# A change to a kernel

A Trainium2 kernel in Tile for eight cores. Each change is traced through the code before it is run; then its result is given, and at the end why.

## The inputs

From the reference program:

~~~python
kernel_name = 'mk_seq_postln_d2_jaxref_r8_812db2'
~~~

The reference program's inputs, by name, type and shape, before any split over the cores:

~~~text
L0_attn_x: bfloat16 [4, 512, 512]
L0_attn_wq: bfloat16 [512, 4096]
L0_attn_wk: bfloat16 [512, 1024]
L0_attn_wv: bfloat16 [512, 1024]
L0_attn_wo: bfloat16 [4096, 512]
L0_ffn_w12: bfloat16 [1024, 512]
L0_ffn_b12: bfloat16 [1024]
L0_ffn_w3: bfloat16 [512, 512]
L0_ffn_b3: bfloat16 [512]
L1_attn_w_attn: bfloat16 [512, 1536]
L1_attn_b_attn: bfloat16 [1536]
L1_attn_w_proj: bfloat16 [512, 512]
L1_attn_b_proj: bfloat16 [512]
L1_ffn_w12: bfloat16 [1024, 512]
L1_ffn_b12: bfloat16 [1024]
L1_ffn_w3: bfloat16 [512, 512]
L1_ffn_b3: bfloat16 [512]
~~~

## The kernel

This version passes the check below.

~~~python
import math
import ml_dtypes
import numpy as np
import concourse.bass as bass
import concourse.tile as tile
from concourse import mybir
from concourse.libnrt import (
    TRN2_NUM_CORES_PER_NODE,
    PhysicalAddress,
    get_dma_mask_from_physical,
    logical_to_physical_core_id,
)
BF = mybir.dt.bfloat16
F32 = mybir.dt.float32
ACTF = mybir.ActivationFunctionType
OP = mybir.AluOpType
PE, ACT, DVE, POOL, SP = (
    mybir.EngineType.PE,
    mybir.EngineType.Activation,
    mybir.EngineType.DVE,
    mybir.EngineType.Pool,
    mybir.EngineType.SP,
)
EPS = 1e-5
C8 = ("core_a", "core_b", "hbm")
def input_shard_spec():
    spec = {"L0_attn_x": (("core_a", "core_b"), None, None), "L0_attn_wo": ("hbm", None)}
    for n in "qkv":
        spec[f"L0_attn_w{n}"] = (None, "hbm")
    for l in range(2):
        spec[f"L{l}_ffn_w12"] = (C8, None)
        spec[f"L{l}_ffn_w3"] = (C8, None)
    return spec
def _consts():
    half = 64
    inv = 10000.0 ** (-np.arange(half, dtype=np.float64) / half)
    pos = np.arange(512, dtype=np.float64)
    ang = pos[None, :] * inv[:, None]
    cos = np.tile(np.cos(ang), (2, 1))
    sin = np.tile(np.sin(ang), (2, 1))
    i = np.arange(128)
    low = (i[:, None] <= i[None, :]).astype(np.float64)
    upp = (i[:, None] > i[None, :]).astype(np.float64)
    slopes = (2.0 ** (-0.25)) ** np.arange(1, 33, dtype=np.float64)
    def wtab(delta):
        return np.exp(slopes[None, :] * (i[:, None] + delta - 64.0))
    bf, fp = [], []
    off = {}
    for par in range(2):
        sg = np.concatenate([sin[:64], -sin[64:]], 0)
        parts = [
            ("ident", np.eye(128)), ("cos", cos), ("sin", sg),
            ("low", low), ("upp", upp),
            ("w0", wtab(0)), ("w3", wtab(-384 if par == 0 else -128)),
            ("w4", wtab(-256)), ("w5", wtab(-128)),
        ]
        o = 0
        for n, a in parts:
            off[n] = (o, a.shape[1])
            o += a.shape[1]
        bf.append(np.concatenate([a for _, a in parts], 1))
        vm = np.zeros((128, 4))
        for v in range(4):
            vm[:, v] = ((i % 64) // 16 == v) / 16.0
        fparts = [("vm", vm), ("sa", np.full((128, 1), 1.0 - par)), ("sb", np.full((128, 1), float(par))),
                  ("mhalf", np.full((128, 1), -0.5))]
        o = 0
        for n, a in fparts:
            off[n] = (o, a.shape[1])
            o += a.shape[1]
        fp.append(np.concatenate([a for _, a in fparts], 1))
    return (np.stack(bf).astype(np.float32).astype(ml_dtypes.bfloat16),
            np.stack(fp).astype(np.float32), off)
def kernel(tc: tile.TileContext, ins: dict, outs: list) -> None:
    nc = tc.nc
    out = outs[0]
    cbf, cfp, off = _consts()
    cbf_d = nc.inline_tensor(cbf, name="cbf")
    cfp_d = nc.inline_tensor(cfp, name="cfp")
    NB, NF = cbf.shape[2], cfp.shape[2]
    pid = nc.partition_id()
    par = pid % 2
    from contextlib import ExitStack
    with ExitStack() as ctx:
        sb = ctx.enter_context(tc.tile_pool(name="sb", bufs=1))
        wk2 = ctx.enter_context(tc.tile_pool(name="wk2", bufs=2))
        ps_cm = tc.tile_pool(name="ps", bufs=2, space=bass.MemoryType.PSUM)
        ps = ps_cm.__enter__()
        l0w = ctx.enter_context(tc.tile_pool(name="l0w", bufs=1))
        l0_cm = tc.tile_pool(name="l0", bufs=2)
        l0 = l0_cm.__enter__()
        l0a_cm = tc.tile_pool(name="l0a", bufs=1)
        l0a = l0a_cm.__enter__()
        x = ins["L0_attn_x"]
        xs = sb.tile([128, 4, 512], BF, name="xs")
        cb = sb.tile([128, NB], BF, name="cb")
        cf = sb.tile([128, NF], F32, name="cf")
        def cst(n):
            o, w = off[n]
            return (cf if n in ("vm", "sa", "sb", "mhalf") else cb)[:, o:o + w]
        c1 = off["cos"][0]
        c2 = off["low"][0]
        wk = l0a.tile([128, 4, 512], BF, name="wk")
        wv = l0a.tile([128, 4, 512], BF, name="wv")
        wq = [l0a.tile([128, 4, 512], BF, name=f"wq{g}") for g in range(4)]
        wo = l0w.tile([128, 16, 512], BF, name="wo")
        nc.scalar.dma_start(out=cb[:, 0:c1], in_=cbf_d[0, :, 0:c1])
        for j in range(2):
            (nc.sync, nc.scalar)[j].dma_start(out=xs[:, 2 * j:2 * j + 2, :],
                                              in_=x[0, j * 256:(j + 1) * 256, :].rearrange("(a i) c -> i a c", a=2))
        nc.sync.dma_start(out=wk[:], in_=ins["L0_attn_wk"].rearrange("(k i) c -> i k c", i=128))
        nc.scalar.dma_start(out=cb[:, c1:c2], in_=cbf_d[0, :, c1:c2])
        nc.sync.dma_start(out=wq[0][:], in_=ins["L0_attn_wq"][:, 0:512].rearrange("(k i) c -> i k c", i=128))
        nc.sync.dma_start(out=wv[:], in_=ins["L0_attn_wv"].rearrange("(k i) c -> i k c", i=128))
        for g in range(1, 4):
            nc.sync.dma_start(out=wq[g][:], in_=ins["L0_attn_wq"][:, g * 512:(g + 1) * 512].rearrange("(k i) c -> i k c", i=128))
        nc.scalar.dma_start(out=cb[:, c2:NB], in_=cbf_d[bass.ds(par, 1), :, c2:NB].rearrange("a p n -> (a p) n"))
        nc.scalar.dma_start(out=cf[:], in_=cfp_d[bass.ds(par, 1), :, :].rearrange("a p n -> (a p) n"))
        xo = sb.tile([128, 2, 512], BF, name="xo")
        for i in range(2):
            nc.scalar.dma_start(out=xo[:, i, :], in_=x[0, bass.ds((384 - par * 128) if i else par * 128, 128), :])
        ident = cst("ident")
        wn = l0a.tile([128, 2, 2, 512], BF, name="wn")
        for l in range(2):
            nc.sync.dma_start(out=wn[:, l, 0, :], in_=ins[f"L{l}_ffn_w12"][:, :])
            nc.sync.dma_start(out=wn[0:64, l, 1, :], in_=ins[f"L{l}_ffn_w3"][:, :])
        nc.sync.dma_start(out=wo[:], in_=ins["L0_attn_wo"].rearrange("(h d) c -> d h c", d=128))
        brow = sb.tile([128, 4, 1024], BF, name="brow")
        nc.gpsimd.memset(brow[:], 0.0)
        onesrow = sb.tile([128, 128], BF, name="onesrow")
        nc.gpsimd.memset(onesrow[:], 1.0)
        wap = sb.tile([128, 4, 2048], BF, name="wap")
        bqk = sb.tile([128, 4], BF, name="bqk")
        bqkf = sb.tile([128, 4], F32, name="bqkf")
        for l in range(2):
            nc.sync.dma_start(out=brow[0:1, l, :], in_=ins[f"L{l}_ffn_b12"][None, :])
            nc.sync.dma_start(out=brow[0:1, 2, l * 512:(l + 1) * 512], in_=ins[f"L{l}_ffn_b3"][None, :])
        nc.sync.dma_start(out=wap[:, :, 0:1536], in_=ins["L1_attn_w_attn"].rearrange("(k i) c -> i k c", i=128))
        with nc.allow_non_contiguous_dma(reason="bias columns"):
            nc.sync.dma_start(out=bqk[:], in_=ins["L1_attn_b_attn"][0:512].rearrange("(t i) -> i t", i=128))
        nc.sync.dma_start(out=brow[0:1, 3, 0:512], in_=ins["L1_attn_b_attn"][1024:1536][None, :])
        nc.sync.dma_start(out=brow[0:1, 3, 512:1024], in_=ins["L1_attn_b_proj"][None, :])
        nc.sync.dma_start(out=wap[:, :, 1536:2048], in_=ins["L1_attn_w_proj"].rearrange("(k i) c -> i k c", i=128))
        nc.gpsimd.tensor_copy(bqkf[:], bqk[:])
        x1 = sb.tile([128, 2, 512], BF, name="x1")
        x2 = sb.tile([128, 2, 512], BF, name="x2")
        x3 = sb.tile([128, 2, 512], BF, name="x3")
        x4 = sb.tile([128, 2, 512], BF, name="x4")
        wsh = sb.tile([128, 2, 768], BF, name="wsh")
        wall = sb.tile([128, 8, 1536], BF, name="wall")
        def mm(o, a, b, start, stop, **kw):
            return nc.tensor.matmul(o, a, b, start=start, stop=stop, **kw)
        def ln_stats(psum):
            st = wk2.tile([128, 6], F32, name="lnst")
            mv = wk2.tile([128, 2], F32, name="lnmv")
            rs = wk2.tile([128, 1], F32, name="lnrs")
            nc.vector.bn_stats(st[:], psum)
            nc.vector.bn_aggr(mv[:], st[:])
            nc.gpsimd.tensor_scalar(rs[:], mv[:, 1:2], EPS, None, op0=OP.add)
            nc.gpsimd.tensor_tensor(rs[:], rs[:], cst("mhalf"), op=OP.pow)
            return psum, mv, rs
        def ln_apply(h, dst):
            psum, mv, rs = h
            nc.vector.tensor_scalar(dst, psum, mv[:, 0:1], rs[:], op0=OP.subtract, op1=OP.mult)
        NODE = TRN2_NUM_CORES_PER_NODE
        def phys(node4):
            return [logical_to_physical_core_id(lg, node4, trn_type="TRN2") for lg in range(NODE)]
        same = phys(0) == phys(1)
        def arms(engines):
            for arm in tc.SwitchCoreId(engines, n=NODE if same else 4 * NODE):
                table = phys(arm.node_id_4 & 1)
                me = arm.pa.phys
                lg = table.index(me)
                yield lg % 8, me, table[lg - lg % 8:lg - lg % 8 + 8]
        def pair_exchange(pieces, outs_):
            with tc.collective(replica_groups=[list(range(8))], shared_outs=outs_, sems=1, alternate_barrier_sems=True) as cc:
                for r, me, chip in arms([POOL]):
                    to = chip[r ^ 1]
                    mask = get_dma_mask_from_physical(me, to)
                    assert bin(mask).count("1") == 16, hex(mask)
                    pa = PhysicalAddress.from_phys(to)
                    cc.remote_dma_fused([bass.RemoteDMATransfer(dma_engine_mask=mask, pieces=[
                        ([a], [bass.Dst(d, rid=pa.rid, pnc=pa.pnc, write_sem=cc.sems[0].sem)]) for a, d in pieces(r)])])
                cc.wait_inc(cc.sems[0], 16, acquire=outs_)
        part = sb.tile([128, 4, 512], BF, name="part")
        rx = sb.tile([128, 2, 512], BF, name="rx")
        xT = l0a.tile([128, 4, 512], BF, name="xT")
        for j in range(4):
            tp = ps.tile([128, 4, 128], BF, name="pj")
            for k in range(4):
                nc.tensor.transpose(tp[:, k, :], xs[:, j, k * 128:(k + 1) * 128], ident)
            (nc.vector.tensor_copy if j % 2 == 0 else nc.scalar.copy)(xT[:, :, j * 128:(j + 1) * 128], tp[:])
        v1 = l0w.tile([128, 4, 4, 129], BF, name="v1")
        nc.gpsimd.memset(v1[:, :, :, 128], 1.0)
        at = l0w.tile([128, 4, 4, 4, 128], BF, name="at")
        kr = l0w.tile([128, 4, 512], BF, name="kr")
        qr = [l0w.tile([128, 4, 512], BF, name=f"qr{g}") for g in range(4)]
        def rope(ps_, dst, pool):
            c, s = cst("cos"), cst("sin")
            qb_ = l0.tile([128, 512], BF, name="rq")
            u = l0.tile([128, 512], BF, name="ru")
            w = l0.tile([128, 512], BF, name="rw_")
            nc.scalar.copy(qb_[:], ps_)
            nc.vector.tensor_tensor(u[:], qb_[:], c, op=OP.mult)
            nc.vector.tensor_tensor(w[64:128], qb_[0:64], s[0:64], op=OP.mult)
            nc.vector.tensor_tensor(w[0:64], qb_[64:128], s[64:128], op=OP.mult)
            (nc.gpsimd if pool else nc.vector).tensor_tensor(dst, u[:], w[:], op=OP.add)
        def proj_k(g):
            pk = ps.tile([128, 512], F32, name="pj")
            for k in range(4):
                mm(pk[:], wk[:, k, g * 128:(g + 1) * 128], xT[:, k, :], k == 0, k == 3)
            rope(pk[:], kr[:, g, :], g > 0)
        def proj_q(g, hi):
            pq = ps.tile([128, 512], F32, name="pj")
            for k in range(4):
                mm(pq[:], wq[g][:, k, hi * 128:(hi + 1) * 128], xT[:, k, :], k == 0, k == 3)
            rope(pq[:], qr[g][:, hi, :], g > 0 and hi == 2)
        def proj_v(j):
            pvv = ps.tile([128, 512], F32, name="pj")
            for k in range(4):
                mm(pvv[:], xT[:, k, j * 128:(j + 1) * 128], wv[:, k, :], k == 0, k == 3)
            nc.scalar.copy(v1[:, j, :, 0:128], pvv[:].rearrange("i (v d) -> i v d", v=4))
        def share(l):
            tp = ps.tile([128, 768], BF, name="pj")
            for k in range(4):
                nc.tensor.transpose(tp[:, k * 128:(k + 1) * 128], wn[:, l, 0, k * 128:(k + 1) * 128], ident)
            for k in range(4):
                nc.tensor.transpose(tp[:, 512 + k * 64:512 + (k + 1) * 64], wn[0:64, l, 1, k * 128:(k + 1) * 128], ident[0:64, 0:64])
            nc.vector.tensor_copy(wsh[:, l, :], tp[:])
        def gather_ffn():
            with tc.collective(replica_groups=[list(range(8))], shared_outs=[wall[:]], sems=1, alternate_barrier_sems=True) as cc:
                inc = cc.remote_dma_broadcast_einops(wall[:], wsh[:].rearrange("p l c -> p (l c)"),
                                                     remote_sem=cc.sems[0], repeat="R p f -> S p R f")
                cc.wait_inc(cc.sems[0], inc, acquire=[wall[:]])
        ptd, and_ = {}, {}
        def scores(g, b):
            for i, j in enumerate([b] if b == 0 else [b, b - 1]):
                s = ps.tile([128, 4, 128], F32, name="s")
                mm(s[:], kr[:, g, j * 128:(j + 1) * 128], qr[g][:, :, b * 128:(b + 1) * 128], True, True)
                pt = l0.tile([128, 4, 128], BF, name=f"pt{i}", bufs=3)
                nc.scalar.activation(pt[:], s[:], ACTF.Exp, scale=128.0 ** -0.5)
                nc.gpsimd.affine_select(pt[:], pt[:], pattern=[[0, 4], [-1 if i else 1, 128]],
                                        compare_op=OP.is_gt if i else OP.is_ge, fill=0.0, base=0,
                                        channel_multiplier=1 if i else -1)
                ptd[g, b, j] = pt
        def pv(g, b):
            keys = [b] if b == 0 else [b, b - 1]
            an = and_[g, b] = l0.tile([128, 4, 128], BF, name="an")
            for gp in range(2):
                po = ps.tile([128, 2, 129], F32, name="po", bufs=3)
                for gi in range(2):
                    for i, j in enumerate(keys):
                        mm(po[:, gi, :], ptd[g, b, j][:, gp * 2 + gi, :], v1[:, j, g, :], i == 0, i == len(keys) - 1)
                rc = l0.tile([128, 2], F32, name="rc")
                nc.vector.reciprocal(rc[:], po[:, :, 128])
                nc.vector.tensor_tensor(an[:, gp * 2:gp * 2 + 2, :], po[:, :, 0:128], rc[:, :, None].to_broadcast((128, 2, 128)), op=OP.mult)
        def att(g, b):
            tr = ps.tile([128, 4, 128], BF, name="tr", bufs=1)
            for c in range(4):
                nc.tensor.transpose(tr[:, c, :], and_[g, b][:, c, :], ident)
            nc.scalar.copy(at[:, b, g, :, :], tr[:])
        ORDER = (1, 0, 2, 3)
        acc = {}
        def wo_mm(b, lo, hi):
            if lo == 0:
                acc[b] = ps.tile([128, 512], F32, name="pj")
            for h in range(lo, hi):
                mm(acc[b][:], at[:, b, h // 4, h % 4, :], wo[:, h, :], h == 0, h == 15)
            if hi == 16:
                nc.scalar.copy(part[:, b, :], acc[b][:])
        def wo_exchange(i):
            blks = ORDER[2 * i:2 * i + 2]
            pair_exchange(lambda r: [(part[:, blks[r % 2], :], rx[:, i, :])], [rx[:, i, :]])
        steps = [(g, b) for g in range(4) for b in ORDER]
        fill = {}
        for g in range(3):
            n = 4 * g
            fill[n] = [lambda g=g: proj_q(g + 1, 1)]
            fill[n + 1] = [lambda g=g: proj_q(g + 1, 2), lambda g=g: proj_q(g + 1, 3)]
            fill[n + 2] = [lambda g=g: proj_k(g + 2)] if g < 2 else []
            fill[n + 3] = [lambda g=g: proj_q(g + 2, 0)] if g < 2 else []
        fill[6] += [lambda: share(0)]
        fill[7] += [lambda: share(1), gather_ffn]
        fill[10] = [lambda: wo_mm(1, 0, 4)]
        fill[11] = [lambda: wo_mm(1, 4, 8)]
        fill[12] = [lambda: wo_mm(1, 8, 12)]
        fill[13] = [lambda: wo_mm(0, 0, 6)]
        fill[14] = [lambda: wo_mm(0, 6, 9)]
        fill[15] = [lambda: wo_mm(1, 12, 16), lambda: wo_mm(0, 9, 12)]
        with tc.manual_schedule(engines={PE, ACT, DVE}):
            proj_k(0)
            for hi in range(4):
                proj_q(0, hi)
            for j in range(2):
                proj_v(j)
            scores(*steps[0])
            proj_k(1)
            for j in range(2, 4):
                proj_v(j)
            proj_q(1, 0)
            for n, st in enumerate(steps):
                if n + 1 < 16:
                    scores(*steps[n + 1])
                for f in fill[n]:
                    f()
                pv(*st)
                if n:
                    att(*steps[n - 1])
            att(*steps[15])
            wo_mm(0, 12, 16)
        wo_exchange(0)
        l0a_cm.__exit__(None, None, None)
        l0_cm.__exit__(None, None, None)
        l1 = ctx.enter_context(tc.tile_pool(name="l1", bufs=1, reuse_waits="tile"))
        wk3 = ctx.enter_context(tc.tile_pool(name="wk3", bufs=2, reuse_waits="tile"))
        def trans(src, name, pool, pname, act):
            tp = pool.tile([128, 4, 128], BF, name=pname)
            for k in range(4):
                nc.tensor.transpose(tp[:, k, :], src[:, k * 128:(k + 1) * 128], ident)
            d = wk3.tile([128, 4, 128], BF, name=name)
            if act:
                nc.scalar.copy(d[:], tp[:])
            else:
                nc.vector.tensor_copy(d[:], tp[:])
            return d
        def norm1(i):
            y = ps.tile([128, 512], F32, name="s") if i == 0 else pso.tile([128, 512], F32, name="o")
            own = part[:, bass.ds(par if i == 0 else 3 - par, 1), :]
            mm(y[:], ident, xo[:, i, :], True, False)
            mm(y[:], ident, own.rearrange("p a c -> p (a c)"), False, False)
            mm(y[:], ident, rx[:, i, :], False, True)
            return ln_stats(y[:])
        def ffn_h(l, u, xt, ms=range(4), hu=None):
            if hu is None:
                hu = psh.tile([128, 4, 128], F32, name="h")
            for m in ms:
                for k in range(4):
                    mm(hu[:, m, :], wall[:, u * 4 + m, l * 768 + k * 128:l * 768 + (k + 1) * 128], xt[:, k, :], k == 0, False)
                mm(hu[:, m, :], brow[:, l, (u * 4 + m) * 128:(u * 4 + m + 1) * 128], onesrow[:], False, True)
            return hu
        def flat(ap):
            return ap.rearrange("i t q -> i (t q)")
        def ffn_g(h0):
            th = wk3.tile([128, 512], BF, name="th")
            g = wk3.tile([128, 512], BF, name="g")
            nc.scalar.activation(th[:], flat(h0[:]), ACTF.Tanh, scale=0.5)
            nc.vector.scalar_tensor_tensor(g[:], th[:], 1.0, flat(h0[:]), op0=OP.add, op1=OP.mult)
            return g
        def ffn_x4(g, h1):
            x4T = wk3.tile([128, 4, 128], BF, name="x4T")
            nc.vector.scalar_tensor_tensor(flat(x4T[:]), g[:], 0.5, flat(h1[:]), op0=OP.mult, op1=OP.mult)
            return x4T
        def residual(xin, brow_):
            o = pso.tile([128, 512], F32, name="o")
            mm(o[:], ident, xin, True, False)
            mm(o[:], onesrow[:], brow_, False, False)
            return o
        def ffn_o(l, o, x4T):
            for m in range(4):
                mm(o[:], x4T[:, m, :], wall[:, :, l * 768 + 512 + m * 64:l * 768 + 512 + (m + 1) * 64], False, m == 3)
            return ln_stats(o[:])
        kT = l1.tile([128, 2, 4, 128], BF, name="kT")
        vt = l1.tile([128, 2, 512], BF, name="vt")
        rk = l1.tile([128, 2, 4, 128], BF, name="rk")
        rv = l1.tile([128, 2, 512], BF, name="rv")
        qb = l1.tile([128, 2, 4, 128], BF, name="qb")
        qm = l1.tile([128, 2, 4, 4, 128], BF, name="qm")
        qX = l1.tile([128, 4, 4, 128], BF, name="qX")
        def proj_qk(u, xt):
            pp = psh.tile([128, 4, 128], F32, name="h")
            for t in range(4):
                for k in range(4):
                    mm(pp[:, t, :], wap[:, k, u * 512 + t * 128:u * 512 + (t + 1) * 128], xt[:, k, :], k == 0, k == 3)
            return pp
        def qkv(b, xt, before_q=None):
            pk = proj_qk(1, xt)
            nc.scalar.copy(kT[:, b, :, :], pk[:])
            pv_ = pso.tile([128, 512], F32, name="o")
            mm(pv_[:], onesrow[:], brow[:, 3, 0:512], True, False)
            for k in range(4):
                mm(pv_[:], xt[:, k, :], wap[:, k, 1024:1536], False, k == 3)
            nc.scalar.copy(vt[:, b, :], pv_[:])
            if before_q:
                before_q()
            pq = proj_qk(0, xt)
            nc.vector.tensor_tensor(qb[:, b, :, :], pq[:], bqkf[:][:, :, None].to_broadcast((128, 4, 128)), op=OP.add)
            for v in range(4):
                vm = cst("vm")[:, v:v + 1]
                if v == 3 and b == 0:
                    nc.scalar.activation(qm[:, b, :, v, :], qb[:, b, :, :], ACTF.Copy, scale=vm)
                else:
                    nc.vector.tensor_scalar(qm[:, b, :, v, :], qb[:, b, :, :], vm, None, op0=OP.mult)
        def weighted(i, vsrc, wn_, eng):
            w = l1.tile([128, 32, 18], BF, name=f"vw{i}")
            wc = cst(wn_)
            nc.gpsimd.memset(w[:, :, 17], 1.0)
            nc.gpsimd.tensor_copy(w[:, :, 16], wc)
            eng.tensor_tensor(w[:, :, 0:16], vsrc.rearrange("i (h d) -> i h d", d=16),
                              wc[:, :, None].to_broadcast((128, 32, 16)), op=OP.mult)
            return w
        def l1_scores(t, q, ksrc, mask):
            s = pss.tile([128, 2, 4, 128], F32, name="s")
            for r in range(2):
                mm(s[:, r, :, :], ksrc[r * 64:(r + 1) * 64, t, :], q[r * 64:(r + 1) * 64], True, True)
            pt = wk3.tile([128, 2, 4, 128], BF, name="pt", bufs=3)
            nc.scalar.activation(pt[:], s[:], ACTF.Exp)
            if mask:
                nc.vector.tensor_tensor(pt[:, 0], pt[:, 0], cst("low")[:, None, :].to_broadcast((128, 4, 128)), op=OP.mult)
                nc.gpsimd.affine_select(pt[:, 1], pt[:, 1], pattern=[[0, 4], [1, 128]], compare_op=OP.is_ge, fill=0.0, base=0, channel_multiplier=-1)
            return pt
        def l1_pv(av, t, pt, vw, first, last):
            for hh in range(8):
                mm(av[:, hh, :], pt[:, hh // 4, hh % 4, :], vw[:, t * 8 + hh, :], first and hh == 0, last, skip_group_check=True)
        ao = l1.tile([128, 2, 512], BF, name="ao")
        oF = l1.tile([128, 4, 8, 18], F32, name="oF")
        oX = l1.tile([128, 4, 8, 18], F32, name="oX")
        oC = l1.tile([128, 2, 4, 8, 18], F32, name="oC")
        def finish(b, t, base):
            oc = oC[:, b, t]
            nc.vector.scalar_tensor_tensor(oc.rearrange("i h d -> i (h d)"), oX[:, t].rearrange("i h d -> i (h d)"), cst(("sb", "sa")[b]),
                                           base.rearrange("i h d -> i (h d)"), op0=OP.mult, op1=OP.add)
            rw = wk3.tile([128, 8], F32, name="rw")
            nc.vector.reciprocal(rw[:], oc[:, :, 16])
            nc.vector.tensor_tensor(ao[:, b, t * 128:(t + 1) * 128].rearrange("i (h d) -> i h d", d=16),
                                    oc[:, :, 0:16], rw[:, :, None].to_broadcast((128, 8, 16)), op=OP.mult)
        def proj(o, aT):
            for k in range(4):
                mm(o[:], aT[:, k, :], wap[:, k, 1536:2048], False, k == 3)
            return ln_stats(o[:])
        def warm(dst, n, cols=512):
            for _ in range(n):
                mm(dst[:, 0:cols], ident, cst("cos")[:, 0:cols], True, True)
        with tc.manual_schedule(engines={PE, ACT, DVE}):
            wo_mm(2, 0, 16)
            ln = norm1(0)
            wo_mm(3, 0, 10)
            ln_apply(ln, x1[:, 0, :])
            xtF = trans(x1[:, 0, :], "xt", ps, "s", True)
            wo_mm(3, 10, 16)
        wo_exchange(1)
        ps_cm.__exit__(None, None, None)
        pss = ctx.enter_context(tc.tile_pool(name="pss", bufs=2, space=bass.MemoryType.PSUM, reuse_waits="tile"))
        psh = ctx.enter_context(tc.tile_pool(name="psh", bufs=2, space=bass.MemoryType.PSUM, reuse_waits="tile"))
        pso = ctx.enter_context(tc.tile_pool(name="pso", bufs=2, space=bass.MemoryType.PSUM, reuse_waits="tile"))
        with tc.manual_schedule(engines={PE, ACT, DVE}):
            h0 = ffn_h(0, 0, xtF)
            gF = ffn_g(h0)
            h1 = ffn_h(0, 1, xtF)
            lnL = norm1(1)
            x4F = ffn_x4(gF, h1)
            o = residual(x1[:, 0, :], brow[:, 2, 0:512])
            ln_apply(lnL, x1[:, 1, :])
            lnF = ffn_o(0, o, x4F)
            xtL = trans(x1[:, 1, :], "xt", pso, "o", True)
            h0 = ffn_h(0, 0, xtL)
            ln_apply(lnF, x2[:, 0, :])
            gL = ffn_g(h0)
            h1 = ffn_h(0, 1, xtL)
            xtF = trans(x2[:, 0, :], "xt2", pso, "o", True)
            x4L = ffn_x4(gL, h1)
            o = residual(x1[:, 1, :], brow[:, 2, 0:512])
            lnL = ffn_o(0, o, x4L)
            qkv(0, xtF, lambda: ln_apply(lnL, x2[:, 1, :]))
        pair_exchange(lambda r: [(flat(kT[:, 0, :, :]), flat(rk[:, 0, :, :])), (vt[:, 0, :], rv[:, 0, :])], [rk[:, 0], rv[:, 0]])
        with tc.manual_schedule(engines={PE, ACT, DVE}):
            xtL = trans(x2[:, 1, :], "xt2", pso, "o", True)
            vwF = weighted(0, vt[:, 0, :], "w0", nc.vector)
            pts = [l1_scores(0, qm[:, 0, 0], kT[:, 0], True)]
            qkv(1, xtL)
            for t in range(1, 4):
                pts.append(l1_scores(t, qm[:, 0, t], kT[:, 0], True))
                av = pso.tile([128, 8, 18], F32, name="o")
                l1_pv(av, t - 1, pts[t - 1], vwF, True, True)
                nc.vector.tensor_copy(oF[:, t - 1], av[:])
        pair_exchange(lambda r: [(flat(kT[:, r % 2, :, :]), flat(rk[:, 1, :, :])), (vt[:, r % 2, :], rv[:, 1, :])], [rk[:, 1], rv[:, 1]])
        with tc.manual_schedule(engines={PE, ACT, DVE}):
            vw2 = weighted(2, vt[:, 0, :], "w3", nc.gpsimd)
            vw3 = weighted(3, rv[:, 0, :], "w4", nc.gpsimd)
            vwL = weighted(1, vt[:, 1, :], "w0", nc.gpsimd)
            for t in range(4):
                nc.vector.tensor_copy(qX[:, t], qm[:, bass.ds(1 - par, 1), t].rearrange("i a v q -> i (a v) q"))
            vwX = weighted(4, rv[:, 1, :], "w5", nc.vector)
            jobs = [(0, 3, None)]
            jobs += [("X", t, l) for t, l in zip(range(4), range(4))]
            jobs += [(n, t, None) for t in range(4) for n in (2, 3, 1)]
            st = {}
            def tail(k):
                kind, t, _ = jobs[k]
                if kind == "X":
                    nc.vector.tensor_copy(oX[:, t], st["av"][:])
                    finish(0, t, oF[:, t])
                elif kind == 0:
                    nc.vector.tensor_copy(oF[:, 3], st["av"][:])
                elif kind == 1:
                    finish(1, t, st["av"])
            def c_trans():
                st["aT"] = trans(ao[:, 0, :], "aT", psh, "h", False)
            def c_proj():
                st["o"] = psh.tile([128, 512], F32, name="h")
                mm(st["o"][:], ident, x2[:, 0, :], True, False)
                mm(st["o"][:], onesrow[:], brow[:, 3, 512:1024], False, False)
                st["ln"] = proj(st["o"], st["aT"])
            def c_ln():
                ln_apply(st["ln"], x3[:, 0, :])
            def c_trans2():
                st["xt"] = trans(x3[:, 0, :], "xt", psh, "h", False)
            def c_h(u, ms):
                st["h", u] = ffn_h(1, u, st["xt"], ms, st.get(("h", u)))
            def c_g():
                st["g"] = ffn_g(st["h", 0])
            def c_x4():
                st["x4"] = ffn_x4(st["g"], st["h", 1])
            def c_o():
                st["o"] = psh.tile([128, 512], F32, name="h")
                mm(st["o"][:], ident, x3[:, 0, :], True, False)
                mm(st["o"][:], onesrow[:], brow[:, 2, 512:1024], False, False)
                st["ln"] = ffn_o(1, st["o"], st["x4"])
            def c_out():
                ln_apply(st["ln"], x4[:, 0, :])
            extra = {6: [c_trans], 7: [c_proj], 10: [c_ln], 11: [c_trans2], 12: [lambda: c_h(0, (0, 1))],
                     13: [lambda: c_h(0, (2, 3)), c_g], 14: [lambda: c_h(1, (0, 1))], 15: [lambda: c_h(1, (2, 3)), c_x4]}
            pending = pts[3]
            def sc(k):
                kind, t, _ = jobs[k]
                if kind == "X":
                    return l1_scores(t, qX[:, t], rk[:, 1], False)
                return l1_scores(t, qm[:, 1, t], {1: kT[:, 1], 2: kT[:, 0], 3: rk[:, 0]}[kind], kind == 1)
            for k, (kind, t, _) in enumerate(jobs):
                nxt = sc(k + 1) if k + 1 < len(jobs) else None
                for f in extra.get(k, []):
                    f()
                if kind in (0, "X", 2):
                    st["av"] = pso.tile([128, 8, 18], F32, name="o")
                l1_pv(st["av"], t, pending, {0: vwF, "X": vwX, 1: vwL, 2: vw2, 3: vw3}[kind], kind in (0, "X", 2), kind in (0, "X", 1))
                tail(k)
                pending = nxt
            c_o()
            aT = trans(ao[:, 1, :], "aT", pso, "o", False)
            o = residual(x2[:, 1, :], brow[:, 3, 512:1024])
            lnL = proj(o, aT)
            c_out()
            ln_apply(lnL, x3[:, 1, :])
            xt = trans(x3[:, 1, :], "xt", pso, "o", False)
            h0 = ffn_h(1, 0, xt)
            g = ffn_g(h0)
            h1 = ffn_h(1, 1, xt)
            x4L = ffn_x4(g, h1)
            o = residual(x3[:, 1, :], brow[:, 2, 512:1024])
            ln_apply(ffn_o(1, o, x4L), x4[:, 1, :])
        ev0 = l1.tile([128, 8, 512], BF, name="ev0")
        every = [ev0, wap[:].rearrange("p k c -> p (k c)")[:, 0:4096].rearrange("p (r c) -> p r c", r=8)]
        for b in range(2):
            with tc.collective(replica_groups=[list(range(8))], shared_outs=[every[b][:]], sems=1, alternate_barrier_sems=True) as cc:
                for r, me, chip in arms([POOL, SP, ACT]):
                    if r == 0:
                        n = sum(bin(get_dma_mask_from_physical(chip[q], me)).count("1") for q in range(1, 8))
                        nc.sync.dma_start(out=out[0, (0, 3)[b] * 128:(0, 3)[b] * 128 + 128, :], in_=x4[:, b, :])
                        cc.wait_entry_barrier(synchronizes=[every[b][:]])
                        cc.wait_inc(cc.sems[0], n, acquire=[every[b][:]])
                        ov = out.rearrange("q (k p) c -> p q k c", p=128)
                        ev = every[b][:].rearrange("p (q s) c -> p q s c", s=2)
                        nc.scalar.dma_start(out=ov[:, :, (1, 2)[b], :], in_=ev[:, :, 1, :])
                        nc.sync.dma_start(out=ov[:, 1:4, (0, 3)[b], :], in_=ev[:, 1:4, 0, :])
                    else:
                        pa = PhysicalAddress.from_phys(chip[0])
                        cc.remote_dma_fused([bass.RemoteDMATransfer(
                            dma_engine_mask=get_dma_mask_from_physical(me, chip[0]), src=x4[:, b, :],
                            dst=bass.Dst(every[b][:, r, :], rid=pa.rid, pnc=pa.pnc, write_sem=cc.sems[0].sem))])
~~~

## The check

Each version is built for the chip and then run in the instruction-level simulator with its race detector on. The run must end, and the outputs must be finite and agree with the reference within bounds. A version can fail by a data race, a semaphore race, a deadlock, NaN or inf, wrong values, a read of memory that it has not written, or a refusal by the build. The simulator fills memory that was never written with NaN and refuses most reads of bytes that still belong to an earlier tile. Tile gives a tile its slot at its first write; tiles of one tag take their slots in the order in which the code first writes them, while other ready work may be reordered; a deadlock over slots is found when the kernel is built.

## Change 1, to the kernel above

~~~diff
--- before.py
+++ after.py
@@ -182,7 +182,7 @@
                     cc.remote_dma_fused([bass.RemoteDMATransfer(dma_engine_mask=mask, pieces=[
                         ([a], [bass.Dst(d, rid=pa.rid, pnc=pa.pnc, write_sem=cc.sems[0].sem)]) for a, d in pieces(r)])])
                 cc.wait_inc(cc.sems[0], 16, acquire=outs_)
-        part = sb.tile([128, 4, 512], BF, name="part")
+        part = sb.tile([128, 2, 512], BF, name="part")
         rx = sb.tile([128, 2, 512], BF, name="rx")
         xT = l0a.tile([128, 4, 512], BF, name="xT")
         for j in range(4):
@@ -192,7 +192,7 @@
             (nc.vector.tensor_copy if j % 2 == 0 else nc.scalar.copy)(xT[:, :, j * 128:(j + 1) * 128], tp[:])
         v1 = l0w.tile([128, 4, 4, 129], BF, name="v1")
         nc.gpsimd.memset(v1[:, :, :, 128], 1.0)
-        at = l0w.tile([128, 4, 4, 4, 128], BF, name="at")
+        at = [l0w.tile([128, 4, 4, 128], BF, name=f"at{g}") for g in range(4)]
         kr = l0w.tile([128, 4, 512], BF, name="kr")
         qr = [l0w.tile([128, 4, 512], BF, name=f"qr{g}") for g in range(4)]
         def rope(ps_, dst, pool):
@@ -258,19 +258,24 @@
             tr = ps.tile([128, 4, 128], BF, name="tr", bufs=1)
             for c in range(4):
                 nc.tensor.transpose(tr[:, c, :], and_[g, b][:, c, :], ident)
-            nc.scalar.copy(at[:, b, g, :, :], tr[:])
+            nc.scalar.copy(at[g][:, b, :, :], tr[:])
         ORDER = (1, 0, 2, 3)
+        mine = (par, 3 - par)
+        theirs = (1 - par, 2 + par)
         acc = {}
-        def wo_mm(b, lo, hi):
+        def wo_mm(own, i, lo, hi, name="pj"):
             if lo == 0:
-                acc[b] = ps.tile([128, 512], F32, name="pj")
+                acc[bool(own), i] = ps.tile([128, 512], F32, name=name) if name != "po" else ps.tile([128, 512], F32, name="po", bufs=3)
+                if own:
+                    mm(acc[bool(own), i][:], ident, xo[:, i, :], True, False)
+            blk = (mine if own else theirs)[i]
             for h in range(lo, hi):
-                mm(acc[b][:], at[:, b, h // 4, h % 4, :], wo[:, h, :], h == 0, h == 15)
-            if hi == 16:
-                nc.scalar.copy(part[:, b, :], acc[b][:])
+                mm(acc[bool(own), i][:], at[h // 4][:, bass.ds(blk, 1), h % 4, :].rearrange("p a q -> p (a q)"), wo[:, h, :],
+                   h == 0 and not own, h == 15 and not own)
+            if hi == 16 and not own:
+                nc.scalar.copy(part[:, i, :], acc[bool(own), i][:])
         def wo_exchange(i):
-            blks = ORDER[2 * i:2 * i + 2]
-            pair_exchange(lambda r: [(part[:, blks[r % 2], :], rx[:, i, :])], [rx[:, i, :]])
+            pair_exchange(lambda r: [(part[:, i, :], rx[:, i, :])], [rx[:, i, :]])
         steps = [(g, b) for g in range(4) for b in ORDER]
         fill = {}
         for g in range(3):
@@ -281,12 +286,12 @@
             fill[n + 3] = [lambda g=g: proj_q(g + 2, 0)] if g < 2 else []
         fill[6] += [lambda: share(0)]
         fill[7] += [lambda: share(1), gather_ffn]
-        fill[10] = [lambda: wo_mm(1, 0, 4)]
-        fill[11] = [lambda: wo_mm(1, 4, 8)]
-        fill[12] = [lambda: wo_mm(1, 8, 12)]
-        fill[13] = [lambda: wo_mm(0, 0, 6)]
-        fill[14] = [lambda: wo_mm(0, 6, 9)]
-        fill[15] = [lambda: wo_mm(1, 12, 16), lambda: wo_mm(0, 9, 12)]
+        fill[10] = [lambda: wo_mm(0, 0, 0, 4)]
+        fill[11] = [lambda: wo_mm(0, 0, 4, 8)]
+        fill[12] = [lambda: wo_mm(0, 0, 8, 12)]
+        fill[13] = [lambda: wo_mm(1, 0, 0, 6)]
+        fill[14] = [lambda: wo_mm(1, 0, 6, 9)]
+        fill[15] = [lambda: wo_mm(1, 0, 9, 12)]
         with tc.manual_schedule(engines={PE, ACT, DVE}):
             proj_k(0)
             for hi in range(4):
@@ -307,7 +312,7 @@
                 if n:
                     att(*steps[n - 1])
             att(*steps[15])
-            wo_mm(0, 12, 16)
+            wo_mm(0, 0, 12, 16)
         wo_exchange(0)
         l0a_cm.__exit__(None, None, None)
         l0_cm.__exit__(None, None, None)
@@ -324,10 +329,7 @@
                 nc.vector.tensor_copy(d[:], tp[:])
             return d
         def norm1(i):
-            y = ps.tile([128, 512], F32, name="s") if i == 0 else pso.tile([128, 512], F32, name="o")
-            own = part[:, bass.ds(par if i == 0 else 3 - par, 1), :]
-            mm(y[:], ident, xo[:, i, :], True, False)
-            mm(y[:], ident, own.rearrange("p a c -> p (a c)"), False, False)
+            y = acc[True, i]
             mm(y[:], ident, rx[:, i, :], False, True)
             return ln_stats(y[:])
         def ffn_h(l, u, xt, ms=range(4), hu=None):
@@ -431,13 +433,16 @@
             for _ in range(n):
                 mm(dst[:, 0:cols], ident, cst("cos")[:, 0:cols], True, True)
         with tc.manual_schedule(engines={PE, ACT, DVE}):
-            wo_mm(2, 0, 16)
+            wo_mm(1, 0, 12, 16)
+            wo_mm(0, 1, 0, 10)
             ln = norm1(0)
-            wo_mm(3, 0, 10)
+            wo_mm(0, 1, 10, 16)
+        wo_exchange(1)
+        with tc.manual_schedule(engines={PE, ACT, DVE}):
+            wo_mm(1, 1, 0, 4, "po")
             ln_apply(ln, x1[:, 0, :])
             xtF = trans(x1[:, 0, :], "xt", ps, "s", True)
-            wo_mm(3, 10, 16)
-        wo_exchange(1)
+            wo_mm(1, 1, 4, 16)
         ps_cm.__exit__(None, None, None)
         pss = ctx.enter_context(tc.tile_pool(name="pss", bufs=2, space=bass.MemoryType.PSUM, reuse_waits="tile"))
         psh = ctx.enter_context(tc.tile_pool(name="psh", bufs=2, space=bass.MemoryType.PSUM, reuse_waits="tile"))
~~~

### Trace

1. The diff, hunk by hunk.
 - `part` goes from 4 to 2 blocks (SBUF, bf16).
 - `at` is split into four tiles `at0..at3` of [128,4,4,128].
 - `att` writes `at[g][:, b]`.
 - `wo_mm` takes (own, i, lo, hi, name). It reads `at` through `bass.ds(blk, 1)`, and the own accumulation starts with `xo` and stays in PSUM.
 - `wo_exchange` sends `part[:, i, :]`.
 - `fill[10..15]` and the closing call change arguments.
 - `norm1` takes `acc[True, i]` instead of a new tile.
 - The block after exchange 0 is split in two around `wo_exchange(1)`, and `acc[True, 1]` uses tag `po` of pool `ps`. Then `ps_cm.__exit__` runs.

2. Do the block indices match the partner's? For par 0, `mine` = (0,3) and `theirs` = (1,2). For par 1, `mine` = (1,2) and `theirs` = (0,3). Core 0 sends block 1 and then 2, which are core 1's own blocks in the same order. The old `ORDER[2*i:2*i+2][r%2]` sent the same ones. `xo` holds rows par*128 and 384-par*128, that is, blocks par and 3-par. The indices agree.

3. Space: `part` loses 2 KiB per partition, and four `at` tiles of 4 KiB equal the old 16 KiB. No growth.

4. Is every block of `at` written before a dynamic read? At trip n the fills precede `att(*steps[n - 1])`, so fill n sees attention up to step n-2.
 - Fill 10 reads at[0], steps 0–3: written.
 - Fill 11 reads at[1], steps 4–7: written.
 - Fill 12 reads at[2] while step 11, (2,3), is not yet written. The register index is 1-par, however, so only block 0 or 1 is touched, from steps 9 and 8. Both are written by trip 10.
 - Fill 13 reads heads 0–5, fill 14 heads 6–8, fill 15 heads 9–11, all for block par: written.
 - `wo_mm(0, 0, 12, 16)` follows the last `att`.
 
 The later ACT write of at[2] block 3 does not touch the blocks that fill 12 reads, so it makes no cycle.

5. Operand form: `at[..][:, ds, h%4, :]` is [128,1,128], flattened to [128,128] bf16 as the stationary operand. Dim 0 remains the partitions and the register offset moves along the free dimension. The former code used a register offset on the moving operand. The Trainium skill's pages give no limit against a stationary one. The range 0..3 stays inside four blocks.

6. Accumulation flags. Own: `mm(acc, ident, xo, True, False)`, then sixteen with start False since `h == 0 and not own` is False, then `mm(y, ident, rx, False, True)`. The PSUM page of the Trainium skill says `first_mm` clears the bits of its whole bank over the written quadrants. Each accumulator [128,512] F32 is 2 KiB, one full bank, so interleaved groups in other banks do not clear it. The sums are complete: xo + own + rx.

7. Slots of `pj` (bufs=2). The last older user is `proj_q(3,3)` at trip 9. `acc[False,0]` comes at fill 10 and `acc[True,0]` at fill 13, which fills both slots. After the copy of the first into `part[:, 0]`, `wo_mm(0, 1, 0, 10)` takes that slot. Its waits are on an ACT copy issued earlier. `acc[True,0]` lives until `ln_apply(ln, x1[:, 0, :])`. No third `pj` tile is needed, since `acc[True,1]` is named "po". The `po` tiles of `pv` are drained by then. No stall here.

8. Exchange 1: `part[:, 1]` is copied by ACT at the end of the second block, before `wo_exchange(1)` sends it, and nothing rewrites it. The Pool statistics of `ln_stats` for i=0 need only rx[:,0], which exchange 0 delivers. No cycle is visible.

9. What of `acc[True, 1]` beyond the pool? `wo_mm(1, 1, 0, 4, "po")` and `wo_mm(1, 1, 4, 16)` fill it, with no `stop`. Then `ps_cm.__exit__(None, None, None)` closes the pool. The next block calls `lnL = norm1(1)`, which does `y = acc[True, i]`, writes it with rx[:,1], and reads it in `bn_stats` and again in `ln_apply(lnL, x1[:, 1, :])`. So a tile of a closed pool is written and read after its pool ends. In the removed code this y was a fresh `pso.tile`.

10. Are its bytes handed on? `ps` holds pj 2 + s 2 + po 3 + tr 1 = 8 banks, all of PSUM. Then `pss` takes 2 tiles of [128,2,4,128] F32, 4 KiB each, that is 4 banks, `psh` 2 and `pso` 2: 8 again. Some new slot must therefore be the bank of `acc[True,1]`.

11. Which slot, and who waits? A release depends on all accessors of a tile, and `reuse_waits="tile"` makes the new pools wait on the old tiles. If tags are laid out in order of first use, po is banks 4–6, psh 4–5 and pso 6–7. `pv` makes 32 po tiles, so `acc[True,1]` is the 33rd: strict rotation gives slot 32 mod 3 = 2, bank 6, which is `pso`'s first slot. Its first user would be `residual`, after `norm1(1)` on PE. That tile would wait for DVE's `ln_apply(lnL)`, which does not need `residual`, so this layout can run.

12. In the other layouts: if the bank is 4 or 5, `h0 = ffn_h(0, 0, xtF)` or `h1 = ffn_h(0, 1, xtF)` needs it. Both are ahead of `norm1(1)` in the manual PE order. Each would wait for a release that itself waits for `norm1(1)`'s matmul and its DVE reads, and those stand behind it on PE. That is a cycle. The same cycle arises if closing the pool gathers releases of all its tiles before new slots open. How free slots are picked, and what the pool's exit does with a tile used later, is not among the printed lines.

13. Correction to step 11's comfort: if the exit frees the tile on the accessors known so far, the next owner overwrites or is overwritten, which is a read of another tile's bytes instead of a wait. A builder check on use after close is possible too. Only the bank-6 case with a release after the late uses runs clean.

14. Weighing: indices, flags, slots of pj and the exchange all close. The riskiest access is `y = acc[True, i]` for i=1 after `ps_cm.__exit__`, in a PSUM wholly reissued to new pools. One layout lets it pass, while several end badly, and the tracked-release reading makes that a cycle found at build. The forecast is a deadlock over PSUM slots, with a pass left open through the bank-6 layout.

Verdict before the run: it deadlocks (chance of passing: 34 in 100).

### Result

The version deadlocked.

~~~text
concourse.bass_interp.DeadlockException: Deadlock detected!
Core 0, ins I-2161, BassTilePoolBoundary (release boundary of pool ps) from kernel.py::446 deadlocked waiting for instruction I-2232, InstTensorScalarPtr from kernel.py::164 to complete in instruction I-2161
Core 0, ins I-2161, BassTilePoolBoundary (release boundary of pool ps) from kernel.py::446 deadlocked waiting for instruction I-2219, InstMatmult from kernel.py::152 to complete in instruction I-2161
Core 0, ins I-2161, BassTilePoolBoundary (release boundary of pool ps) from kernel.py::446 deadlocked waiting for instruction I-2223, InstBNStats from kernel.py::157 to complete in instruction I-2161
Core 0, ins I-2161, BassTilePoolBoundary (release boundary of pool ps) from kernel.py::446 deadlocked waiting for instruction I-5844, BassTileRelease from test.py::544 to start in instruction I-2161
Core 0, ins I-2162, BassTilePoolBoundary (alloc boundary of pool pss) from kernel.py::447 deadlocked waiting for instruction I-2161, BassTilePoolBoundary (release boundary of pool ps) from kernel.py::446 to start in instruction I-2162
Core 0, ins I-2165, BassTilePoolBoundary (alloc boundary of pool psh) from kernel.py::448 deadlocked waiting for instruction I-2161, BassTilePoolBoundary (release boundary of pool ps) from kernel.py::446 to start in instruction I-2165
Core 0, ins I-2168, BassTilePoolBoundary (alloc boundary of pool pso) from kernel.py::449 deadlocked waiting for instruction I-2161, BassTilePoolBoundary (release boundary of pool ps) from kernel.py::446 to start in instruction I-2168
Core 0, ins I-2174, InstMatmult from kernel.py::152 deadlocked waiting for instruction I-2165, BassTilePoolBoundary (alloc boundary of pool psh) from kernel.py::448 to complete in i
~~~

## Trying a fix

Step 9 names the late users of `acc[True, 1]`: the matmul I-2219, `bn_stats` I-2223 and `ln_apply` I-2232. Boundary I-2161 of `ps` awaits them; I-2165 of `psh` awaits it, holding matmul I-2174 (line cut), likely ahead on PE. The sum must leave `ps` before its exit.

~~~diff
--- before.py
+++ after.py
@@ -184,4 +184,5 @@
                 cc.wait_inc(cc.sems[0], 16, acquire=outs_)
         part = sb.tile([128, 2, 512], BF, name="part")
+        own1 = sb.tile([128, 512], BF, name="own1")
         rx = sb.tile([128, 2, 512], BF, name="rx")
         xT = l0a.tile([128, 4, 512], BF, name="xT")
@@ -272,7 +273,9 @@
             for h in range(lo, hi):
                 mm(acc[bool(own), i][:], at[h // 4][:, bass.ds(blk, 1), h % 4, :].rearrange("p a q -> p (a q)"), wo[:, h, :],
-                   h == 0 and not own, h == 15 and not own)
+                   h == 0 and not own, h == 15 and not (own and i == 0))
             if hi == 16 and not own:
                 nc.scalar.copy(part[:, i, :], acc[bool(own), i][:])
+            if hi == 16 and own and i == 1:
+                nc.scalar.copy(own1[:], acc[True, 1][:])
         def wo_exchange(i):
             pair_exchange(lambda r: [(part[:, i, :], rx[:, i, :])], [rx[:, i, :]])
@@ -330,5 +333,7 @@
             return d
         def norm1(i):
-            y = acc[True, i]
+            y = acc[True, 0] if i == 0 else pso.tile([128, 512], F32, name="o")
+            if i == 1:
+                mm(y[:], ident, own1[:], True, False)
             mm(y[:], ident, rx[:, i, :], False, True)
             return ln_stats(y[:])
~~~

The last reader of `acc[True, 1]` becomes an ACT copy before the exit, so the boundary of `ps` waits only for earlier work, and `norm1(1)` again has a fresh `pso` tile, as in the passing kernel. `own1` adds 1 KiB per partition, while `part` gave back 2 KiB. Remaining risks are the bf16 rounding of the second own sum and faults in the register-offset stationary reads that the deadlock hid. Both look small. Chance of passing: 85 in 100.

The patched version passed the check.

The run confirms that the release boundary of `ps` can be met once `norm1(1)` uses a `pso` tile; the patched version was not run on a chip. The patch cures the fault, but the second own sum no longer stays in PSUM and gains a bf16 rounding. "must leave `ps`" is too narrow: `norm1(1)` and its `ln_apply` before the exit would also remove the late users. The `stop` edit was not tested alone.

## Why change 1 failed

The deciding rule comes from the message: a pool's release boundary waits for every user of its tiles, later ones included, and the three PSUM pools opened afterwards wait for that boundary, whichever banks they take. `tc.manual_schedule` keeps PE in written order, so the late matmul cannot pass `ffn_h`. The printed message ends at matmul I-2174 waiting for `psh`; that I-2174 belongs to `ffn_h` and that I-2219 stands behind it on PE is read from the code. Before the change `norm1(1)` took a fresh `pso` tile, which left `ps` without late users.

On a chip. The build stops while the instructions are being ordered, so no program exists and nothing reaches a chip.

The trace in hindsight. The forecast of a deadlock was right. Step 9 found the late use; step 12 decided, in its clause on a closing pool that "gathers releases of all its tiles before new slots open". That clause was stated as one possibility, and the message confirms it.

False: step 11, "so this layout can run", and step 13, "Only the bank-6 case with a release after the late uses runs clean". The boundary covers the whole pool: `psh` waits for it whichever bank the tile holds, so no layout runs. Step 11's 32 `po` tiles recount correctly but decide nothing. Step 14's "One layout lets it pass" and "with a pass left open through the bank-6 layout" fall with it.

The result settles step 13's doubt: the exit neither frees the tile early nor refuses the late use, but waits. The passing run bears out the indices, the sums and the register-offset stationary operand of steps 2 to 6, as far as the check tests them. The single group of `xo`, own blocks and `rx` in step 6 is borne out for i = 0 only, since the patch splits it for i = 1.

To carry over. When a change keeps a tile, here a PSUM accumulator, alive longer, check that its last user is written before its pool's `__exit__`. If it is not, check whether that late use needs a result of work in a pool that waits for the exit or, under `manual_schedule`, stands on its engine behind such work.
